# A change to a kernel

A Trainium2 kernel in raw Bass. Each change is traced through the code before it is run; then its result is given, and at the end why.

## The inputs

From the reference program:

~~~python
kernel_name = 'mk_vit_tower_d1_tok_img512_r4_0f24f9'
~~~

The reference program's inputs, by name, type and shape:

~~~text
x: float32 [64, 3, 196, 196]
L0_tok_W: float32 [128, 588]
L0_tok_b: float32 [128]
L0_tok_token: float32 [1, 128]
L0_tok_pos: float32 [197, 128]
L0_attn_Wk: float32 [128, 128]
L0_attn_bk: float32 [128]
L0_attn_Wv: float32 [128, 128]
L0_attn_bv: float32 [128]
L0_attn_Wq: float32 [128, 128]
L0_attn_bq: float32 [128]
L0_attn_Wo: float32 [128, 128]
L0_attn_bo: float32 [128]
L0_ffn_r_w1: float32 [128, 32]
L0_ffn_r_b1: float32 [32]
L0_ffn_r_w2: float32 [32, 3]
L0_ffn_r_b2: float32 [3]
L0_ffn_wq0: float32 [128, 128]
L0_ffn_wk0: float32 [128, 128]
L0_ffn_wv0: float32 [128, 128]
L0_ffn_wo0: float32 [128, 128]
L0_ffn_wq1: float32 [128, 128]
L0_ffn_wk1: float32 [128, 64]
L0_ffn_wv1: float32 [128, 64]
L0_ffn_wo1: float32 [128, 128]
L0_ffn_wq2: float32 [128, 128]
L0_ffn_wk2: float32 [128, 16]
L0_ffn_wv2: float32 [128, 16]
L0_ffn_wo2: float32 [128, 128]
~~~

## The kernel

This version passes the check below. Parts that the changes do not touch are left out, as marked.

~~~python
from contextlib import ExitStack
import concourse.bass as bass
from concourse import mybir
B, C, H, P, D = 64, 3, 196, 14, 128
N = H // P
S = N * N + 1
T = (S + 1) // 2
SP = 2 * T
IN = C * P * P
HEADS, DK = 8, 16
KV = (8, 4, 1)
ROWS = C * P
SHIFTS = 3
STEPS = (P + SHIFTS - 1) // SHIFTS
KROWS = SHIFTS * ROWS
WIDE = (N - 1) * P + STEPS
LR, DECAY, EPS = 0.1, 0.9, 1e-05
RING = 4
SPLIT = 4
BIAS_ROW = 96
CHUNK = 2 * SP
F32 = mybir.dt.float32
F32R = mybir.dt.float32r
I32 = mybir.dt.int32
ALU = mybir.AluOpType
ACT = mybir.ActivationFunctionType
AX = mybir.AxisListType
class Image:
    def __init__(self, round_, ring):
        self.round, self.ring = round_, ring
    @property
    def i(self):
        return self.round * RING + self.ring
    def back(self, lag):
        return Image(self.round + (self.ring - lag) // RING, (self.ring - lag) % RING)
    def exists(self):
        return not isinstance(self.round, int) or 0 <= self.i < B
    def has(self, earlier):
        return not isinstance(self.round, int) or self.i >= earlier
def run_slots(engine, slot, lag):
    for n in range(2 * RING):
        slot(Image(n // RING, n % RING))
    with engine.Fori(2, B // RING) as turn:
        for u in range(RING):
            slot(Image(turn, u))
    for n in range(B, B + lag):
        slot(Image(n // RING, n % RING))
def two(ap):
    return ap.rearrange("p (t e) -> p t e", t=2)
def prepare(nc, keep, ins):
    with ExitStack() as ctx:
        sb = lambda name, shape, dt=F32: ctx.enter_context(nc.sbuf_tensor(name, shape, dt))
        sem = lambda name: ctx.enter_context(nc.semaphore(name))
# ... lines 54 to 62 left out
        ps = ctx.enter_context(nc.psum_tensor("prep_ps", [128, 8, 512], F32))
# ... lines 64 to 83 left out
        block = ctx.enter_context(nc.Block())
        @block.sync
        def _(sp):
            for to, of in loads:
                sp.dma_start(to, of).then_inc(loaded, 16)
            sp.wait_ge(loaded, 16 * len(loads))
        @block.gpsimd
        def _(pool):
            ident = keep["ident"]
            nc.gpsimd.memset(ident[:, :], 0.0).then_inc(pool_step, 1)
            nc.gpsimd.iota(steps_i[:, :], pattern=[[1, SP]], base=-1, channel_multiplier=-1).then_inc(pool_step, 1)
            nc.gpsimd.memset(base_t[:, :], DECAY).then_inc(pool_step, 1)
            nc.gpsimd.memset(keep["half"][:, :], -0.5).then_inc(pool_step, 1)
            pool.wait_ge(pool_step, 4)
            nc.gpsimd.affine_select(out=ident[:, :], in_=ident[:, :], compare_op=ALU.not_equal, fill=1.0, base=0,
                                    pattern=[[-1, 128]], channel_multiplier=1).then_inc(pool_step, 1)
            nc.gpsimd.tensor_copy(steps_f[:, :], steps_i[:, :]).then_inc(pool_step, 1)
            pool.wait_ge(pool_step, 6)
            nc.gpsimd.tensor_tensor(power[:, :], base_t[:, :], steps_f[:, :], ALU.pow).then_inc(pool_step, 1)
            pool.wait_ge(pool_step, 7)
            nc.gpsimd.tensor_scalar(power[:, :], power[:, :], LR, None, ALU.mult).then_inc(pool_step, 1)
            pool.wait_ge(pool_step, 8)
            nc.gpsimd.affine_select(out=keep["mask"][:, 0:SP], in_=power[:, :], compare_op=ALU.is_ge, fill=0.0,
                                    base=-1, pattern=[[1, SP]], channel_multiplier=-1).then_inc(pool_step, 1)
            pool.wait_ge(pool_step, 9)
            nc.gpsimd.tensor_copy(keep["mask"][:, SP:SP + T], keep["mask"][:, 0:T]).then_inc(pool_step, 1)
        @block.vector
        def _(dve):
            nc.vector.memset(w_perm[:, :, :], 0.0).then_inc(dve_step, 1)
            dve.wait_ge(dve_step, 1)
            dve.wait_ge(loaded, 16 * len(loads))
            for g in range(SHIFTS):
                for s in range(STEPS):
                    if g * STEPS + s < P:
                        src = w_rows[:, :].rearrange("h (r j) -> h r j", j=P)[:, :, g * STEPS + s]
                        last = nc.vector.tensor_copy(w_perm[:, s, g * ROWS:(g + 1) * ROWS], src)
            last.then_inc(dve_step, 1)
            nc.vector.tensor_copy(bv_wide[:, :], bv_col[:, :].to_broadcast([D, T])).then_inc(dve_step, 1)
            for i, n in enumerate(KV):
                rep = HEADS // n
                sets = keep["sets"][:, i * 4 * D:(i + 1) * 4 * D].rearrange("p (w e) -> p w e", w=4)
                nc.vector.tensor_copy(sets[:, 0, :].rearrange("p (d h) -> p d h", d=DK),
                                      raw[i][0][:, :].rearrange("p (h d) -> p d h", d=DK))
                for g in range(rep):
                    nc.vector.tensor_copy(
                        sets[:, 1, :].rearrange("p (d r g) -> p d r g", d=DK, g=rep)[:, :, :, g],
                        raw[i][1][:, :].rearrange("p (r d) -> p d r", d=DK))
                    nc.vector.tensor_copy(
                        sets[:, 2, :].rearrange("p (r g d) -> p r g d", d=DK, g=rep)[:, :, g, :],
                        raw[i][2][:, :].rearrange("p (r d) -> p r d", d=DK))
                last = nc.vector.tensor_copy(sets[:, 3, :], raw[i][3][:, :])
            last.then_inc(dve_step, 1)
            dve.wait_ge(pe_step, 1)
            nc.vector.tensor_scalar(keep["add_t"][:, 1:S], ps[:, 6, 1:S], b_col[:, :], None, ALU.add)
            nc.vector.tensor_tensor(keep["add_t"][:, 0:1], ps[:, 6, 0:1], token_col[:, :], ALU.add).then_inc(dve_step, 1)
        @block.tensor
        def _(pe):
            pe.wait_ge(pool_step, 10)
            pe.wait_ge(dve_step, 3)
            pe.wait_ge(loaded, 16 * len(loads))
            ident = keep["ident"]
            nc.tensor.transpose(ps[:, 6, 0:T], pos_rows[:, 0, :], ident[0:T, 0:T])
            nc.tensor.transpose(ps[:, 6, T:S], pos_rows[0:S - T, 1, :], ident[0:S - T, 0:S - T]).then_inc(pe_step, 1)
            nc.tensor.transpose(ps[:, 5, 0:D], wv[:, :], ident[:, :]).then_inc(pe_step, 1)
            for s in range(STEPS):
                last = nc.tensor.transpose(ps[:, s, 0:D], w_perm[:, s, :], ident[:, :])
            last.then_inc(pe_step, 1)
            pe.wait_ge(act_step, 1)
            nc.tensor.matmul(ps[:, 7, 0:D], wv_t[:, :], wo[:, :], start=True, stop=True).then_inc(pe_step, 1)
            pe.wait_ge(act_step, 3)
            nc.tensor.matmul(ps[0:T, 7, 0:D], bv_wide[:, :], wo[:, :], start=True, stop=True).then_inc(pe_step, 1)
        @block.scalar
        def _(act):
            act.wait_ge(pe_step, 2)
            nc.scalar.activation(wv_t[:, :], ps[:, 5, 0:D], ACT.Copy).then_inc(act_step, 1)
            act.wait_ge(pe_step, 3)
            nc.scalar.activation(keep["w_tok"][:, :, :], ps[:, 0:STEPS, 0:D], ACT.Copy).then_inc(act_step, 1)
            act.wait_ge(pe_step, 4)
            nc.scalar.activation(keep["wvo"][:, :], ps[:, 7, 0:D], ACT.Copy).then_inc(act_step, 1)
            act.wait_ge(pe_step, 5)
            nc.scalar.activation(keep["bvo"][:, 0, :], ps[0:T, 7, 0:D], ACT.Copy)
            nc.scalar.activation(keep["bvo"][:, 1, :], ps[0:T, 7, 0:D], ACT.Copy).then_inc(act_step, 1)
def first(nc, keep, image):
    with ExitStack() as ctx:
        sb = lambda name, shape, dt=F32: ctx.enter_context(nc.sbuf_tensor(name, shape, dt))
        sem = lambda name: ctx.enter_context(nc.semaphore(name))
        ident, add_t, x2t, h1, sums = (keep[k] for k in ("ident", "add_t", "x2t", "h1", "sums"))
# ... lines 171 to 181 left out
        ps = ctx.enter_context(nc.psum_tensor("ps", [128, 8, 512], F32))
        TOK, ROW, XT1, QK, VV, SC, OUT, XT2 = range(8)
# ... lines 184 to 188 left out
        qk_done, v_done, qk_ready, v_ready = (sem(x) for x in ("qk_done", "v_done", "qk_ready", "v_ready"))
# ... lines 190 to 192 left out
        IMG_DMAS = 16 * SHIFTS * C
        LAG = 6
        block = ctx.enter_context(nc.Block())
        def h1_of(b):
            return two(h1[:, bass.ds(b.i * 2 * D, 2 * D)])
        @block.sync
        def _(sp):
            sp.wait_ge(set_up, 1)
            def slot(b):
                if not b.exists():
                    return
                if b.has(RING):
                    sp.wait_ge(patches_done, b.i - RING + 1)
                for g in range(SHIFTS):
                    for c in range(C):
                        x0 = g * STEPS
                        cols = min(WIDE, H - x0)
                        src = image[bass.ds(b.i, 1), c, :, x0:x0 + cols].rearrange("a (i p) w -> (a p) i w", p=P)
                        r0 = g * ROWS + c * P
                        sp.dma_start(img[b.ring][r0:r0 + P, :, 0:cols], src).then_inc(img_in[b.ring], 16)
            run_slots(sp, slot, 0)
# ... lines 214 to 366 left out
        @block.gpsimd
        def _(pool):
            def slot(n):
                b = n.back(5)
                if b.exists():
                    pool.wait_ge(var2_done, b.i + 1)
                    nc.gpsimd.tensor_tensor(rstd2[:, :], var2[:, :], keep["half"][:, :], ALU.pow).then_inc(rstd2_done, 1)
                b = n.back(1)
                if b.exists():
                    pool.wait_ge(var1_done, b.i + 1)
                    nc.gpsimd.tensor_tensor(rstd1[:, :], var1[:, :], keep["half"][:, :], ALU.pow).then_inc(rstd1_done, 1)
            run_slots(pool, slot, LAG)
        @block.scalar
        def _(act):
            act.wait_ge(set_up, 1)
            def slot(n):
                b = n.back(6)
                if b.exists():
                    act.wait_ge(turned2, b.i + 1)
                    nc.scalar.activation(x2t[:, bass.ds(b.i * SP, S)], ps[:, XT2, 0:S], ACT.Copy,
                                         accum_out=sums[:, bass.ds(b.i, 1)]).then_inc(x2t_ready, 1)
                b = n.back(3)
                if b.exists():
                    act.wait_ge(qk_done, b.i + 1)
                    if b.has(1):
                        act.wait_ge(scores_done, b.i)
                    nc.scalar.activation(qkt[:, 0, :], ps[:, QK, 0:SP], ACT.Identity, bias=keep["bq"][:, :])
                    nc.scalar.activation(qkt[:, 1, :], ps[:, QK, SP:2 * SP], ACT.Identity,
                                         bias=keep["bk"][:, :]).then_inc(qk_ready, 1)
                b = n.back(2)
                if b.exists():
                    act.wait_ge(turned1, b.i + 1)
                    if b.has(1):
                        act.wait_ge(v_done, b.i)
                    nc.scalar.activation(x1t[:, 0:S], ps[:, XT1, 0:S], ACT.Copy).then_inc(x1t_ready, 1)
            run_slots(act, slot, LAG)
def route(nc, keep):
    with ExitStack() as ctx:
        sb = lambda name, shape, dt=F32: ctx.enter_context(nc.sbuf_tensor(name, shape, dt))
        sem = lambda name: ctx.enter_context(nc.semaphore(name))
        HID, K = D // 4, len(KV)
        mean = sb("mean", [D, B])
        hidden = sb("hidden", [HID, B])
        logits, e, prob = sb("logits", [B, K]), sb("e", [B, K]), sb("prob_r", [B, K])
        nmax, total, rtotal = sb("nmax", [B, 1]), sb("total", [B, 1]), sb("rtotal", [B, 1])
        best12, not0, is2 = sb("best12", [B, 1]), sb("not0", [B, 1]), sb("is2", [B, 1])
        choice = sb("choice_col", [B, 128])
        ps = ctx.enter_context(nc.psum_tensor("route_ps", [128, 3, 512], F32))
        v, p, a = sem("route_v"), sem("route_p"), sem("route_a")
        block = ctx.enter_context(nc.Block())
        @block.vector
        def _(dve):
            nc.vector.memset(choice[:, :], 0.0)
            nc.vector.tensor_scalar(mean[:, :], keep["sums"][:, :], 1.0 / S, None, ALU.mult).then_inc(v, 1)
            dve.wait_ge(p, 1)
            nc.vector.tensor_scalar(hidden[:, :], ps[0:HID, 0, 0:B], keep["r_b1"][:, :], 0.0,
                                    ALU.add, ALU.max).then_inc(v, 1)
            dve.wait_ge(p, 2)
            nc.vector.tensor_tensor(logits[:, :], ps[0:B, 1, 0:K], keep["r_b2"][:, :], ALU.add).then_inc(v, 1)
            dve.wait_ge(v, 3)
            nc.vector.tensor_reduce(nmax[:, :], logits[:, :], AX.X, ALU.max, negate=True).then_inc(v, 1)
            dve.wait_ge(a, 1)
            nc.vector.reciprocal(rtotal[:, :], total[:, :]).then_inc(v, 1)
            dve.wait_ge(v, 5)
            nc.vector.tensor_scalar(prob[:, :], e[:, :], rtotal[:, :], None, ALU.mult).then_inc(v, 1)
            dve.wait_ge(v, 6)
            nc.vector.tensor_tensor(best12[:, :], prob[:, 1:2], prob[:, 2:3], ALU.max)
            nc.vector.tensor_tensor(is2[:, :], prob[:, 2:3], prob[:, 1:2], ALU.is_gt).then_inc(v, 1)
            dve.wait_ge(v, 7)
            nc.vector.tensor_tensor(not0[:, :], prob[:, 0:1], best12[:, :], ALU.is_lt).then_inc(v, 1)
            dve.wait_ge(v, 8)
            nc.vector.tensor_scalar(choice[:, 0:1], is2[:, :], 1.0, not0[:, :], ALU.add, ALU.mult).then_inc(v, 1)
            dve.wait_ge(p, 3)
            nc.vector.tensor_copy(keep["choice"][:, :], ps[0:1, 2, 0:B]).then_inc(v, 1)
        @block.scalar
        def _(act):
            act.wait_ge(v, 4)
            nc.scalar.activation(e[:, :], logits[:, :], ACT.Exp, bias=nmax[:, :], accum_out=total[:, :]).then_inc(a, 1)
        @block.tensor
        def _(pe):
            pe.wait_ge(v, 1)
            nc.tensor.matmul(ps[0:HID, 0, 0:B], keep["r_w1"][:, :], mean[:, :], start=True, stop=True).then_inc(p, 1)
            pe.wait_ge(v, 2)
            nc.tensor.matmul(ps[0:B, 1, 0:K], hidden[:, :], keep["r_w2"][:, :], start=True, stop=True).then_inc(p, 1)
            pe.wait_ge(v, 9)
            nc.tensor.transpose(ps[:, 2, 0:B], choice[:, :], keep["ident"][0:B, 0:B]).then_inc(p, 1)
def second(nc, keep, out):
    with ExitStack() as ctx:
        sb = lambda name, shape, dt=F32: ctx.enter_context(nc.sbuf_tensor(name, shape, dt))
        sem = lambda name: ctx.enter_context(nc.semaphore(name))
        ident, x2t, h1 = (keep[k] for k in ("ident", "x2t", "h1"))
        x_in = [sb(f"x_in{j}", [D, SP]) for j in range(RING)]
        w_in = [sb(f"w_in{j}", [D, 4, D]) for j in range(RING)]
        q_stack = [sb(f"q_stack{j}", [BIAS_ROW + 2, HEADS, SP], F32R) for j in range(RING)]
        k_stack = [sb(f"k_stack{j}", [BIAS_ROW + 2, HEADS, SP], F32R) for j in range(RING)]
        qk_hi = [sb(f"qk_hi{j}", [D, 2 * SP], F32R) for j in range(2)]
        qk_lo = [sb(f"qk_lo{j}", [D, 2 * SP], F32R) for j in range(2)]
        v_ones = [sb(f"v_ones{j}", [T, 2, HEADS, 2 * DK]) for j in range(2)]
        top = sb("top", [T, 2, HEADS])
        top_halves = sb("top_halves", [T, 2, 128])
        top_rows = [sb(f"top_rows{j}", [2 * HEADS, SP], F32R) for j in range(2)]
        prob = sb("prob", [T, 4, CHUNK])
# ... lines 469 to 473 left out
        ps = ctx.enter_context(nc.psum_tensor("ps2", [128, 8, 512], F32))
        QK, VT, M0, E0, MIX, FIN = 0, 1, 2, 4, 6, 7
        set_up = sem("set_up2")
        x_loaded = [sem(f"x_loaded{j}") for j in range(RING)]
        w_loaded = [sem(f"w_loaded{j}") for j in range(RING)]
        stacked = [sem(f"stacked{j}") for j in range(RING)]
        top_in = [sem(f"top_in{j}") for j in range(RING)]
        stored = [sem(f"stored{j}") for j in range(RING)]
        qk_done, hi_ready, lo_ready = sem("qk_done2"), sem("hi_ready"), sem("lo_ready")
        v_done, v_ready = sem("v_done2"), sem("v_ready2")
        m_done, m_read, top_done, split_hi, split_done = (sem(x) for x in ("m_done", "m_read", "top_done", "split_hi", "split_done"))
        top_turned, top_ready = sem("top_turned"), sem("top_ready")
        e_done, exp_done, pv_done = sem("e_done"), sem("exp_done"), sem("pv_done")
        mix_ready, mix_rowed, rsum_done, mixed_ready = (sem(x) for x in ("mix_ready", "mix_rowed", "rsum_done", "mixed_ready"))
        mixed_turned, mixed_t_ready, fin_done, h2_ready = (sem(x) for x in ("mixed_turned", "mixed_t_ready", "fin_done", "h2_ready"))
        STACK_DMAS = 16 * 2 * SPLIT
        LAG = 3
        block = ctx.enter_context(nc.Block())
        def keys(kt):
            return T if kt == 0 else S - T
        @block.sync
        def _(sp):
            sp.wait_ge(set_up, 1)
            def fetch(b):
                choice = sp.value_load(keep["choice"][0:1, bass.ds(b.i, 1)], min_val=0, max_val=len(KV) - 1)
                first_column = sp.snap(choice * 4 * D)
                if b.has(RING):
                    sp.wait_ge(v_done, b.i - RING + 1)
                sp.dma_start(x_in[b.ring][:, :], x2t[:, bass.ds(b.i * SP, SP)]).then_inc(x_loaded[b.ring], 16)
                if b.has(RING):
                    sp.wait_ge(fin_done, b.i - RING + 1)
                sp.dma_start(w_in[b.ring][:, :, :].rearrange("p w e -> p (w e)"),
                             keep["sets"][:, bass.ds(first_column, 4 * D)]).then_inc(w_loaded[b.ring], 16)
            def slot(n):
                b = n
                if b.exists():
                    fetch(b)
                    sp.wait_ge(hi_ready, b.i + 1)
                    hi, lo = qk_hi[b.ring % 2], qk_lo[b.ring % 2]
                    for half, qs, ks in ((hi, (0, 1), (0, 2)), (lo, (2, 3), (1, 3))):
                        if half is lo:
                            sp.wait_ge(lo_ready, b.i + 1)
                        for to, at, groups in ((q_stack, 0, qs), (k_stack, SP, ks)):
                            for s in groups:
                                sp.dma_start(to[b.ring][s * DK:(s + 1) * DK, :, :].bitcast(F32),
                                             half[:, at:at + SP].bitcast(F32)).then_inc(stacked[b.ring], 16)
                b = n.back(1)
                if b.exists():
                    sp.wait_ge(top_ready, b.i + 1)
                    sp.dma_start(q_stack[b.ring][BIAS_ROW:BIAS_ROW + 2, :, :].bitcast(F32),
                                 top_rows[b.ring % 2][:, :].bitcast(F32)).then_inc(top_in[b.ring], 16)
                b = n.back(3)
                if b.exists():
                    sp.wait_ge(h2_ready, b.i + 1)
                    for t in range(2):
                        sp.dma_start(out[bass.ds(b.i, 1), t * T:t * T + keys(t), :].rearrange("a s e -> (a s) e"),
                                     h2[b.ring % 2][0:keys(t), t, :]).then_inc(stored[b.ring], 16)
            run_slots(sp, slot, LAG)
            for j in range(RING):
                sp.wait_ge(stored[j], 32 * B // RING)
        @block.tensor
        def _(pe):
            pe.wait_ge(set_up, 1)
            def project_qk(b):
                pe.wait_ge(x_loaded[b.ring], 16 * (b.round + 1))
                pe.wait_ge(w_loaded[b.ring], 16 * (b.round + 1))
                if b.has(1):
                    pe.wait_ge(lo_ready, b.i)
                nc.tensor.matmul(ps[:, QK, 0:SP], w_in[b.ring][:, 0, :], x_in[b.ring][:, :], start=True, stop=True)
                nc.tensor.matmul(ps[:, QK, SP:2 * SP], w_in[b.ring][:, 1, :], x_in[b.ring][:, :],
                                 start=True, stop=True).then_inc(qk_done, 1)
            def project_v(b):
                if b.has(1):
                    pe.wait_ge(top_ready, b.i)
                for t in range(2):
                    last = nc.tensor.matmul(ps[0:T, VT, t * D:(t + 1) * D], x_in[b.ring][:, t * T:(t + 1) * T],
                                            w_in[b.ring][:, 2, :], start=True, stop=True)
                last.then_inc(v_done, 1)
            def max_scores(b, c):
                if c == 0:
                    pe.wait_ge(stacked[b.ring], STACK_DMAS * (b.round + 1))
                if b.has(1) or c >= 2:
                    pe.wait_ge(m_read, 8 * b.i + c - 1)
                qt = c // 4
                for j in range(2):
                    h = 2 * (c % 4) + j
                    last = nc.tensor.matmul(ps[0:T, M0 + c % 2, j * SP:(j + 1) * SP],
                                            q_stack[b.ring][0:BIAS_ROW, h, qt * T:(qt + 1) * T],
                                            k_stack[b.ring][0:BIAS_ROW, h, :], start=True, stop=True)
                last.then_inc(m_done, 1)
            def key_scores(b, c):
                if c == 0:
                    pe.wait_ge(top_in[b.ring], 16 * (b.round + 1))
                if b.has(1) or c >= 2:
                    pe.wait_ge(exp_done, 8 * b.i + c - 1)
                kt = (c // 2) % 2
                for j in range(2):
                    h = 4 * (c // 4) + 2 * (c % 2) + j
                    last = nc.tensor.matmul(ps[0:T, E0 + c % 2, j * SP:(j + 1) * SP],
                                            k_stack[b.ring][:, h, kt * T:(kt + 1) * T],
                                            q_stack[b.ring][:, h, :], start=True, stop=True)
                last.then_inc(e_done, 1)
            def mix_values(b, g, kt):
                if g == 0 and kt == 0:
                    pe.wait_ge(v_ready, b.i + 1)
                    if b.has(1):
                        pe.wait_ge(mix_ready, b.i)
                pe.wait_ge(exp_done, 8 * b.i + 4 * g + 2 * kt + 2)
                for j in range(4):
                    c = 4 * g + 2 * kt + j // 2
                    last = nc.tensor.matmul(ps[32 * j:32 * j + 32, MIX, g * SP:(g + 1) * SP],
                                            v_ones[b.ring % 2][0:keys(kt), kt, 4 * g + j, :],
                                            prob[0:keys(kt), c % 4, (j % 2) * SP:(j % 2 + 1) * SP],
                                            start=(kt == 0), stop=(kt == 1))
                last.then_inc(pv_done, 1)
            def turn_top(b):
                pe.wait_ge(split_done, b.i + 1)
                pe.wait_ge(v_ready, b.i + 1)
                for t in range(2):
                    last = nc.tensor.transpose(ps[:, VT, t * T:(t + 1) * T], top_halves[:, t, :], ident[0:T, 0:T])
                last.then_inc(top_turned, 1)
            def row_mix(b):
                pe.wait_ge(mix_ready, b.i + 1)
                if b.has(1):
# ... lines 598 to 602 left out
                last.then_inc(mix_rowed, 1)
            def turn_mixed(b):
                pe.wait_ge(mixed_ready, b.i + 1)
                for t in range(2):
                    last = nc.tensor.transpose(ps[:, FIN, t * T:(t + 1) * T], mixed[:, t, :], ident[0:T, 0:T])
                last.then_inc(mixed_turned, 1)
            def project_out(b):
                pe.wait_ge(mixed_t_ready, b.i + 1)
                for t in range(2):
                    last = nc.tensor.matmul(ps[0:T, FIN, t * D:(t + 1) * D], mixed_t[:, t * T:(t + 1) * T],
                                            w_in[b.ring][:, 3, :], start=True, stop=True)
                last.then_inc(fin_done, 1)
            def slot(n):
                now, maxed, mixing, ending = n, n.back(1), n.back(2), n.back(3)
                plan = [
                    (project_qk, now), (max_scores, maxed, 0), (max_scores, maxed, 1),
                    (key_scores, mixing, 0), (key_scores, mixing, 1), (max_scores, maxed, 2),
                    (row_mix, ending), (max_scores, maxed, 3), (key_scores, mixing, 2), (key_scores, mixing, 3),
                    (max_scores, maxed, 4), (mix_values, mixing, 0, 0), (max_scores, maxed, 5),
                    (key_scores, mixing, 4), (key_scores, mixing, 5), (max_scores, maxed, 6),
                    (mix_values, mixing, 0, 1), (max_scores, maxed, 7), (turn_mixed, ending),
                    (key_scores, mixing, 6), (key_scores, mixing, 7), (turn_top, maxed),
                    (mix_values, mixing, 1, 0), (project_v, now), (project_out, ending), (mix_values, mixing, 1, 1),
                ]
                for step, b, *which in plan:
                    if b.exists():
                        step(b, *which)
            run_slots(pe, slot, LAG)
        @block.vector
        def _(dve):
            nc.vector.memset(top_halves[:, :, :], 0.0)
            for j in range(2):
                nc.vector.memset(v_ones[j][:, :, :, DK:], 1.0)
            for j in range(RING):
                nc.vector.memset(q_stack[j][SPLIT * DK:BIAS_ROW, :, :].bitcast(F32), 0.0)
                nc.vector.memset(k_stack[j][SPLIT * DK:BIAS_ROW, :, :].bitcast(F32), 0.0)
                last = nc.vector.memset(k_stack[j][BIAS_ROW:, :, :].bitcast(F32), 1.0)
            last.then_inc(set_up, 1)
            def low_halves(b):
                dve.wait_ge(hi_ready, b.i + 1)
                if b.has(2):
                    e = b.back(2)
                    dve.wait_ge(stacked[e.ring], STACK_DMAS * (e.round + 1))
                nc.vector.tensor_tensor(qk_lo[b.ring % 2][:, :], ps[:, QK, 0:2 * SP],
                                        qk_hi[b.ring % 2][:, :].bitcast(F32), ALU.subtract).then_inc(lo_ready, 1)
            def maximum(b, c):
                dve.wait_ge(m_done, 8 * b.i + c + 1)
                cols = ps[0:T, M0 + c % 2, 0:CHUNK].rearrange("p (h s) -> p h s", h=2)[:, :, 0:S]
                nc.vector.tensor_reduce(top[:, c // 4, 2 * (c % 4):2 * (c % 4) + 2], cols, AX.X, ALU.max,
                                        negate=True).then_inc(m_read, 1)
            def split_top(b):
                dve.wait_ge(m_read, 8 * b.i + 8)
                if b.has(1):
                    dve.wait_ge(top_turned, b.i)
                nc.vector.tensor_copy(top_halves[:, :, 0:HEADS].bitcast(F32R), top[:, :, :]).then_inc(split_hi, 1)
                dve.wait_ge(split_hi, b.i + 1)
                nc.vector.tensor_tensor(top_halves[:, :, HEADS:2 * HEADS], top[:, :, :], top_halves[:, :, 0:HEADS],
                                        ALU.subtract).then_inc(split_done, 1)
            def normalise(b):
                dve.wait_ge(mix_rowed, b.i + 1)
                view = ps[0:T, FIN, :].rearrange("p (x c) -> p x c", c=2 * DK)
                nc.vector.reciprocal(rsum[:, :], view[:, :, DK]).then_inc(rsum_done, 1)
                dve.wait_ge(rsum_done, b.i + 1)
                if b.has(1):
                    dve.wait_ge(mixed_turned, b.i)
                nc.vector.tensor_tensor(mixed[:, :, :].rearrange("p t (x c) -> p (t x) c", c=DK), view[:, :, 0:DK],
                                        rsum[:, :].unsqueeze(2).to_broadcast([T, 16, DK]),
                                        ALU.mult).then_inc(mixed_ready, 1)
            def finish(b):
                dve.wait_ge(fin_done, b.i + 1)
                if b.has(2):
                    e = b.back(2)
                    dve.wait_ge(stored[e.ring], 32 * (e.round + 1))
                nc.vector.tensor_tensor(h2[b.ring % 2][:, :, :], two(ps[0:T, FIN, 0:2 * D]),
                                        two(h1[:, bass.ds(b.i * 2 * D, 2 * D)]), ALU.add).then_inc(h2_ready, 1)
            def slot(n):
                now, maxed, ending = n, n.back(1), n.back(3)
                plan = [(maximum, maxed, 0), (low_halves, now), (maximum, maxed, 1), (maximum, maxed, 2),
                        (normalise, ending)]
                plan += [(maximum, maxed, c) for c in range(3, 8)]
                plan += [(split_top, maxed), (finish, ending)]
                for step, b, *which in plan:
                    if b.exists():
                        step(b, *which)
            run_slots(dve, slot, LAG)
        @block.scalar
        def _(act):
            act.wait_ge(set_up, 1)
            def high_halves(b):
                act.wait_ge(qk_done, b.i + 1)
                if b.has(2):
                    e = b.back(2)
                    act.wait_ge(stacked[e.ring], STACK_DMAS * (e.round + 1))
                nc.scalar.activation(qk_hi[b.ring % 2][:, :], ps[:, QK, 0:2 * SP], ACT.Copy).then_inc(hi_ready, 1)
            def exponent(b, c):
                act.wait_ge(e_done, 8 * b.i + c + 1)
                if b.has(1) or c >= 4:
                    act.wait_ge(pv_done, 4 * b.i + c // 2 - 1)
                nc.scalar.activation(prob[:, c % 4, :], ps[0:T, E0 + c % 2, 0:CHUNK], ACT.Exp,
                                     scale=DK ** -0.5).then_inc(exp_done, 1)
            def keep_mix(b):
                act.wait_ge(pv_done, 4 * (b.i + 1))
                if b.has(1):
                    act.wait_ge(mix_rowed, b.i)
                nc.scalar.activation(mix[:, :, :].rearrange("p g s -> p (g s)"), ps[:, MIX, 0:2 * SP],
                                     ACT.Copy).then_inc(mix_ready, 1)
            def keep_mixed_t(b):
                act.wait_ge(mixed_turned, b.i + 1)
                if b.has(1):
                    act.wait_ge(fin_done, b.i)
                nc.scalar.activation(mixed_t[:, :], ps[:, FIN, 0:SP], ACT.Copy).then_inc(mixed_t_ready, 1)
            def top_row(b):
                act.wait_ge(top_turned, b.i + 1)
                if b.has(2):
                    e = b.back(2)
                    act.wait_ge(top_in[e.ring], 16 * (e.round + 1))
                nc.scalar.activation(top_rows[b.ring % 2][:, :], ps[0:2 * HEADS, VT, 0:SP], ACT.Copy).then_inc(top_ready, 1)
            def keep_v(b):
                act.wait_ge(v_done, b.i + 1)
                if b.has(2):
                    act.wait_ge(pv_done, 4 * (b.i - 1))
                nc.scalar.activation(v_ones[b.ring % 2][:, :, :, 0:DK],
                                     ps[0:T, VT, 0:2 * D].rearrange("p (t h d) -> p t h d", t=2, d=DK),
                                     ACT.Copy).then_inc(v_ready, 1)
            def slot(n):
                now, maxed, mixing, ending = n, n.back(1), n.back(2), n.back(3)
                plan = [(keep_mix, ending), (high_halves, now)]
                plan += [(exponent, mixing, c) for c in range(6)]
                plan += [(keep_mixed_t, ending), (exponent, mixing, 6), (exponent, mixing, 7),
                         (top_row, maxed), (keep_v, now)]
                for step, b, *which in plan:
                    if b.exists():
                        step(b, *which)
            run_slots(act, slot, LAG)
def build(nc, ins, out):
    with ExitStack() as whole:
        sb = lambda name, shape, dt=F32: whole.enter_context(nc.sbuf_tensor(name, shape, dt))
        keep = {
            "ident": sb("ident", [128, 128]),
            "r_w1": sb("r_w1", [D, D // 4]), "r_b1": sb("r_b1", [D // 4, 1]),
            "r_w2": sb("r_w2", [D // 4, len(KV)]), "r_b2": sb("r_b2", [B, len(KV)]),
            "sets": sb("sets", [D, len(KV) * 4 * D]),
            "x2t": sb("x2t", [D, B * SP]), "h1": sb("h1", [T, B * 2 * D]),
            "sums": sb("sums", [D, B]), "choice": sb("choice", [1, B], I32),
        }
        with ExitStack() as part:
            sb = lambda name, shape: part.enter_context(nc.sbuf_tensor(name, shape, F32))
# ... lines 750 to 755 left out
            }
            prepare(nc, keep, ins)
            first(nc, keep, ins["x"])
        route(nc, keep)
        second(nc, keep, out)
INPUTS = ["x", "L0_tok_W", "L0_tok_b", "L0_tok_token", "L0_tok_pos",
          "L0_attn_Wk", "L0_attn_bk", "L0_attn_Wv", "L0_attn_bv", "L0_attn_Wq", "L0_attn_bq", "L0_attn_Wo", "L0_attn_bo",
# ... lines 763 to 766 left out
def kernel(**inputs):
# ... lines 768 to 772 left out
    for name in INPUTS:
        a = np.ascontiguousarray(inputs[name])
        arrays[f"in_{name}"] = a
        ins[name] = nc.dram_tensor(f"in_{name}", a.shape, mybir.dt.from_np(a.dtype), kind="ExternalInput").ap()
    out = nc.dram_tensor("out", (B, S, D), F32, kind="ExternalOutput").ap()
# ... lines 778 to 780 left out
~~~

## The check

Each version is built for the chip and then run in the instruction-level simulator with its race detector on. The run must end, and the outputs must be finite and agree with the reference within bounds. A version can fail by a data race, a semaphore race, a deadlock, NaN or inf, wrong values, a read of memory that it has not written, or a refusal by the build. The simulator fills memory that was never written with NaN and refuses most reads of bytes that still belong to an earlier tile.

## Change 1, to the kernel above

~~~diff
--- before.py
+++ after.py
@@ -17,7 +17,7 @@
 LR, DECAY, EPS = 0.1, 0.9, 1e-05
 RING = 4
 SPLIT = 4
-BIAS_ROW = 96
+BIAS_ROW = SPLIT * DK + 2
 CHUNK = 2 * SP
 F32 = mybir.dt.float32
 F32R = mybir.dt.float32r
@@ -438,6 +438,11 @@
             nc.vector.tensor_scalar(choice[:, 0:1], is2[:, :], 1.0, not0[:, :], ALU.add, ALU.mult).then_inc(v, 1)
             dve.wait_ge(p, 3)
             nc.vector.tensor_copy(keep["choice"][:, :], ps[0:1, 2, 0:B]).then_inc(v, 1)
+        @block.gpsimd
+        def _(pool):
+            for j in range(RING):
+                nc.gpsimd.memset(keep["stack"][j][SPLIT * DK:, :, 0, :].bitcast(F32), 0.0)
+                nc.gpsimd.memset(keep["stack"][j][SPLIT * DK:, :, 1, :].bitcast(F32), 1.0)
         @block.scalar
         def _(act):
             act.wait_ge(v, 4)
@@ -454,13 +459,11 @@
     with ExitStack() as ctx:
         sb = lambda name, shape, dt=F32: ctx.enter_context(nc.sbuf_tensor(name, shape, dt))
         sem = lambda name: ctx.enter_context(nc.semaphore(name))
-        ident, x2t, h1 = (keep[k] for k in ("ident", "x2t", "h1"))
+        ident, x2t, h1, stack = (keep[k] for k in ("ident", "x2t", "h1", "stack"))
         x_in = [sb(f"x_in{j}", [D, SP]) for j in range(RING)]
-        w_in = [sb(f"w_in{j}", [D, 4, D]) for j in range(RING)]
-        q_stack = [sb(f"q_stack{j}", [BIAS_ROW + 2, HEADS, SP], F32R) for j in range(RING)]
-        k_stack = [sb(f"k_stack{j}", [BIAS_ROW + 2, HEADS, SP], F32R) for j in range(RING)]
-        qk_hi = [sb(f"qk_hi{j}", [D, 2 * SP], F32R) for j in range(2)]
-        qk_lo = [sb(f"qk_lo{j}", [D, 2 * SP], F32R) for j in range(2)]
+        w_in = [sb(f"w_in{j}", [D, 3, D]) for j in range(RING)]
+        wo_in = [sb(f"wo_in{j}", [D, D]) for j in range(2)]
+        qk = [sb(f"qk{j}", [D, 4, SP], F32R) for j in range(2)]
         v_ones = [sb(f"v_ones{j}", [T, 2, HEADS, 2 * DK]) for j in range(2)]
         top = sb("top", [T, 2, HEADS])
         top_halves = sb("top_halves", [T, 2, 128])
@@ -474,77 +477,85 @@
         ps = ctx.enter_context(nc.psum_tensor("ps2", [128, 8, 512], F32))
         QK, VT, M0, E0, MIX, FIN = 0, 1, 2, 4, 6, 7
         set_up = sem("set_up2")
-        x_loaded = [sem(f"x_loaded{j}") for j in range(RING)]
-        w_loaded = [sem(f"w_loaded{j}") for j in range(RING)]
+        x_copied, w_copied, wo_copied = sem("x_copied"), sem("w_copied"), sem("wo_copied")
         stacked = [sem(f"stacked{j}") for j in range(RING)]
         top_in = [sem(f"top_in{j}") for j in range(RING)]
         stored = [sem(f"stored{j}") for j in range(RING)]
         qk_done, hi_ready, lo_ready = sem("qk_done2"), sem("hi_ready"), sem("lo_ready")
         v_done, v_ready = sem("v_done2"), sem("v_ready2")
-        m_done, m_read, top_done, split_hi, split_done = (sem(x) for x in ("m_done", "m_read", "top_done", "split_hi", "split_done"))
+        m_done, m_read, split_hi, split_done = (sem(x) for x in ("m_done", "m_read", "split_hi", "split_done"))
         top_turned, top_ready = sem("top_turned"), sem("top_ready")
         e_done, exp_done, pv_done = sem("e_done"), sem("exp_done"), sem("pv_done")
         mix_ready, mix_rowed, rsum_done, mixed_ready = (sem(x) for x in ("mix_ready", "mix_rowed", "rsum_done", "mixed_ready"))
         mixed_turned, mixed_t_ready, fin_done, h2_ready = (sem(x) for x in ("mixed_turned", "mixed_t_ready", "fin_done", "h2_ready"))
-        STACK_DMAS = 16 * 2 * SPLIT
-        LAG = 3
+        STACK_DMAS = 16 * SPLIT
+        LAG = 4
         block = ctx.enter_context(nc.Block())
         def keys(kt):
             return T if kt == 0 else S - T
+        @block.gpsimd
+        def _(pool):
+            def weights_of(b):
+                choice = pool.value_load(keep["choice"][0:1, bass.ds(b.i, 1)], min_val=0, max_val=len(KV) - 1)
+                return pool.snap(choice * 4 * D)
+            def copy_in(b):
+                first_column = weights_of(b)
+                if b.has(RING):
+                    pool.wait_ge(v_done, b.i - RING + 1)
+                nc.gpsimd.tensor_copy(w_in[b.ring][:, :, :].rearrange("p w e -> p (w e)"),
+                                      keep["sets"][:, bass.ds(first_column, 3 * D)]).then_inc(w_copied, 1)
+                nc.gpsimd.tensor_copy(x_in[b.ring][:, :], x2t[:, bass.ds(b.i * SP, SP)]).then_inc(x_copied, 1)
+            def copy_wo(b):
+                first_column = weights_of(b)
+                if b.has(2):
+                    pool.wait_ge(fin_done, b.i - 1)
+                nc.gpsimd.tensor_copy(wo_in[b.ring % 2][:, :],
+                                      keep["sets"][:, bass.ds(first_column + 3 * D, D)]).then_inc(wo_copied, 1)
+            def slot(n):
+                if n.exists():
+                    copy_in(n)
+                b = n.back(3)
+                if b.exists():
+                    copy_wo(b)
+            run_slots(pool, slot, 3)
         @block.sync
         def _(sp):
             sp.wait_ge(set_up, 1)
-            def fetch(b):
-                choice = sp.value_load(keep["choice"][0:1, bass.ds(b.i, 1)], min_val=0, max_val=len(KV) - 1)
-                first_column = sp.snap(choice * 4 * D)
-                if b.has(RING):
-                    sp.wait_ge(v_done, b.i - RING + 1)
-                sp.dma_start(x_in[b.ring][:, :], x2t[:, bass.ds(b.i * SP, SP)]).then_inc(x_loaded[b.ring], 16)
-                if b.has(RING):
-                    sp.wait_ge(fin_done, b.i - RING + 1)
-                sp.dma_start(w_in[b.ring][:, :, :].rearrange("p w e -> p (w e)"),
-                             keep["sets"][:, bass.ds(first_column, 4 * D)]).then_inc(w_loaded[b.ring], 16)
             def slot(n):
                 b = n
                 if b.exists():
-                    fetch(b)
-                    sp.wait_ge(hi_ready, b.i + 1)
-                    hi, lo = qk_hi[b.ring % 2], qk_lo[b.ring % 2]
-                    for half, qs, ks in ((hi, (0, 1), (0, 2)), (lo, (2, 3), (1, 3))):
-                        if half is lo:
-                            sp.wait_ge(lo_ready, b.i + 1)
-                        for to, at, groups in ((q_stack, 0, qs), (k_stack, SP, ks)):
-                            for s in groups:
-                                sp.dma_start(to[b.ring][s * DK:(s + 1) * DK, :, :].bitcast(F32),
-                                             half[:, at:at + SP].bitcast(F32)).then_inc(stacked[b.ring], 16)
-                b = n.back(1)
+                    sp.wait_ge(lo_ready, b.i + 1)
+                    for s, (q_half, k_half) in enumerate(((0, 2), (0, 3), (1, 2), (1, 3))):
+                        sp.dma_start(stack[b.ring][s:SPLIT * DK:SPLIT, :, :, :].bitcast(F32),
+                                     qk[b.ring % 2][:, q_half:k_half + 1:k_half - q_half, :].bitcast(F32)
+                                     ).then_inc(stacked[b.ring], 16)
+                b = n.back(2)
                 if b.exists():
                     sp.wait_ge(top_ready, b.i + 1)
-                    sp.dma_start(q_stack[b.ring][BIAS_ROW:BIAS_ROW + 2, :, :].bitcast(F32),
+                    sp.dma_start(stack[b.ring][BIAS_ROW:BIAS_ROW + 2, :, 0, :].bitcast(F32),
                                  top_rows[b.ring % 2][:, :].bitcast(F32)).then_inc(top_in[b.ring], 16)
-                b = n.back(3)
+                b = n.back(5)
                 if b.exists():
                     sp.wait_ge(h2_ready, b.i + 1)
                     for t in range(2):
                         sp.dma_start(out[bass.ds(b.i, 1), t * T:t * T + keys(t), :].rearrange("a s e -> (a s) e"),
                                      h2[b.ring % 2][0:keys(t), t, :]).then_inc(stored[b.ring], 16)
-            run_slots(sp, slot, LAG)
+            run_slots(sp, slot, LAG + 1)
             for j in range(RING):
                 sp.wait_ge(stored[j], 32 * B // RING)
         @block.tensor
         def _(pe):
             pe.wait_ge(set_up, 1)
             def project_qk(b):
-                pe.wait_ge(x_loaded[b.ring], 16 * (b.round + 1))
-                pe.wait_ge(w_loaded[b.ring], 16 * (b.round + 1))
+                pe.wait_ge(x_copied, b.i + 1)
+                pe.wait_ge(w_copied, b.i + 1)
                 if b.has(1):
                     pe.wait_ge(lo_ready, b.i)
                 nc.tensor.matmul(ps[:, QK, 0:SP], w_in[b.ring][:, 0, :], x_in[b.ring][:, :], start=True, stop=True)
                 nc.tensor.matmul(ps[:, QK, SP:2 * SP], w_in[b.ring][:, 1, :], x_in[b.ring][:, :],
                                  start=True, stop=True).then_inc(qk_done, 1)
             def project_v(b):
-                if b.has(1):
-                    pe.wait_ge(top_ready, b.i)
+                pe.wait_ge(top_ready, b.i + 1)
                 for t in range(2):
                     last = nc.tensor.matmul(ps[0:T, VT, t * D:(t + 1) * D], x_in[b.ring][:, t * T:(t + 1) * T],
                                             w_in[b.ring][:, 2, :], start=True, stop=True)
@@ -558,8 +569,8 @@
                 for j in range(2):
                     h = 2 * (c % 4) + j
                     last = nc.tensor.matmul(ps[0:T, M0 + c % 2, j * SP:(j + 1) * SP],
-                                            q_stack[b.ring][0:BIAS_ROW, h, qt * T:(qt + 1) * T],
-                                            k_stack[b.ring][0:BIAS_ROW, h, :], start=True, stop=True)
+                                            stack[b.ring][0:BIAS_ROW, h, 0, qt * T:(qt + 1) * T],
+                                            stack[b.ring][0:BIAS_ROW, h, 1, :], start=True, stop=True)
                 last.then_inc(m_done, 1)
             def key_scores(b, c):
                 if c == 0:
@@ -570,25 +581,27 @@
                 for j in range(2):
                     h = 4 * (c // 4) + 2 * (c % 2) + j
                     last = nc.tensor.matmul(ps[0:T, E0 + c % 2, j * SP:(j + 1) * SP],
-                                            k_stack[b.ring][:, h, kt * T:(kt + 1) * T],
-                                            q_stack[b.ring][:, h, :], start=True, stop=True)
+                                            stack[b.ring][:, h, 1, kt * T:(kt + 1) * T],
+                                            stack[b.ring][:, h, 0, :], start=True, stop=True)
                 last.then_inc(e_done, 1)
-            def mix_values(b, g, kt):
-                if g == 0 and kt == 0:
+            def mix_values(b, g):
+                if g == 0:
                     pe.wait_ge(v_ready, b.i + 1)
                     if b.has(1):
                         pe.wait_ge(mix_ready, b.i)
-                pe.wait_ge(exp_done, 8 * b.i + 4 * g + 2 * kt + 2)
-                for j in range(4):
-                    c = 4 * g + 2 * kt + j // 2
-                    last = nc.tensor.matmul(ps[32 * j:32 * j + 32, MIX, g * SP:(g + 1) * SP],
-                                            v_ones[b.ring % 2][0:keys(kt), kt, 4 * g + j, :],
-                                            prob[0:keys(kt), c % 4, (j % 2) * SP:(j % 2 + 1) * SP],
-                                            start=(kt == 0), stop=(kt == 1))
+                pe.wait_ge(exp_done, 8 * b.i + 4 * g + 4)
+                for kt in range(2):
+                    for j in range(4):
+                        c = 2 * kt + j // 2
+                        last = nc.tensor.matmul(ps[32 * j:32 * j + 32, MIX, g * SP:(g + 1) * SP],
+                                                v_ones[b.ring % 2][0:keys(kt), kt, 4 * g + j, :],
+                                                prob[0:keys(kt), c, (j % 2) * SP:(j % 2 + 1) * SP],
+                                                start=(kt == 0), stop=(kt == 1))
                 last.then_inc(pv_done, 1)
             def turn_top(b):
                 pe.wait_ge(split_done, b.i + 1)
-                pe.wait_ge(v_ready, b.i + 1)
+                if b.has(1):
+                    pe.wait_ge(v_ready, b.i)
                 for t in range(2):
                     last = nc.tensor.transpose(ps[:, VT, t * T:(t + 1) * T], top_halves[:, t, :], ident[0:T, 0:T])
                 last.then_inc(top_turned, 1)
@@ -608,21 +621,21 @@
                 last.then_inc(mixed_turned, 1)
             def project_out(b):
                 pe.wait_ge(mixed_t_ready, b.i + 1)
+                pe.wait_ge(wo_copied, b.i + 1)
                 for t in range(2):
                     last = nc.tensor.matmul(ps[0:T, FIN, t * D:(t + 1) * D], mixed_t[:, t * T:(t + 1) * T],
-                                            w_in[b.ring][:, 3, :], start=True, stop=True)
+                                            wo_in[b.ring % 2][:, :], start=True, stop=True)
                 last.then_inc(fin_done, 1)
             def slot(n):
-                now, maxed, mixing, ending = n, n.back(1), n.back(2), n.back(3)
+                now, maxed, topped, mixing, ending = n, n.back(1), n.back(2), n.back(3), n.back(4)
                 plan = [
-                    (project_qk, now), (max_scores, maxed, 0), (max_scores, maxed, 1),
-                    (key_scores, mixing, 0), (key_scores, mixing, 1), (max_scores, maxed, 2),
-                    (row_mix, ending), (max_scores, maxed, 3), (key_scores, mixing, 2), (key_scores, mixing, 3),
-                    (max_scores, maxed, 4), (mix_values, mixing, 0, 0), (max_scores, maxed, 5),
-                    (key_scores, mixing, 4), (key_scores, mixing, 5), (max_scores, maxed, 6),
-                    (mix_values, mixing, 0, 1), (max_scores, maxed, 7), (turn_mixed, ending),
-                    (key_scores, mixing, 6), (key_scores, mixing, 7), (turn_top, maxed),
-                    (mix_values, mixing, 1, 0), (project_v, now), (project_out, ending), (mix_values, mixing, 1, 1),
+                    (project_qk, now), (mix_values, ending, 1), (max_scores, maxed, 0), (key_scores, mixing, 0),
+                    (max_scores, maxed, 1), (key_scores, mixing, 1), (turn_top, topped), (max_scores, maxed, 2),
+                    (row_mix, ending), (key_scores, mixing, 2), (max_scores, maxed, 3), (key_scores, mixing, 3),
+                    (project_v, topped), (max_scores, maxed, 4), (key_scores, mixing, 4),
+                    (max_scores, maxed, 5), (mix_values, mixing, 0), (turn_mixed, ending), (key_scores, mixing, 5),
+                    (max_scores, maxed, 6), (key_scores, mixing, 6), (project_out, ending),
+                    (max_scores, maxed, 7), (key_scores, mixing, 7),
                 ]
                 for step, b, *which in plan:
                     if b.exists():
@@ -632,19 +645,12 @@
         def _(dve):
             nc.vector.memset(top_halves[:, :, :], 0.0)
             for j in range(2):
-                nc.vector.memset(v_ones[j][:, :, :, DK:], 1.0)
-            for j in range(RING):
-                nc.vector.memset(q_stack[j][SPLIT * DK:BIAS_ROW, :, :].bitcast(F32), 0.0)
-                nc.vector.memset(k_stack[j][SPLIT * DK:BIAS_ROW, :, :].bitcast(F32), 0.0)
-                last = nc.vector.memset(k_stack[j][BIAS_ROW:, :, :].bitcast(F32), 1.0)
+                last = nc.vector.memset(v_ones[j][:, :, :, DK:], 1.0)
             last.then_inc(set_up, 1)
             def low_halves(b):
                 dve.wait_ge(hi_ready, b.i + 1)
-                if b.has(2):
-                    e = b.back(2)
-                    dve.wait_ge(stacked[e.ring], STACK_DMAS * (e.round + 1))
-                nc.vector.tensor_tensor(qk_lo[b.ring % 2][:, :], ps[:, QK, 0:2 * SP],
-                                        qk_hi[b.ring % 2][:, :].bitcast(F32), ALU.subtract).then_inc(lo_ready, 1)
+                nc.vector.tensor_tensor(qk[b.ring % 2][:, 1::2, :], two(ps[:, QK, 0:2 * SP]),
+                                        qk[b.ring % 2][:, 0::2, :].bitcast(F32), ALU.subtract).then_inc(lo_ready, 1)
             def maximum(b, c):
                 dve.wait_ge(m_done, 8 * b.i + c + 1)
                 cols = ps[0:T, M0 + c % 2, 0:CHUNK].rearrange("p (h s) -> p h s", h=2)[:, :, 0:S]
@@ -676,11 +682,10 @@
                 nc.vector.tensor_tensor(h2[b.ring % 2][:, :, :], two(ps[0:T, FIN, 0:2 * D]),
                                         two(h1[:, bass.ds(b.i * 2 * D, 2 * D)]), ALU.add).then_inc(h2_ready, 1)
             def slot(n):
-                now, maxed, ending = n, n.back(1), n.back(3)
+                now, maxed, ending = n, n.back(1), n.back(4)
                 plan = [(maximum, maxed, 0), (low_halves, now), (maximum, maxed, 1), (maximum, maxed, 2),
-                        (normalise, ending)]
-                plan += [(maximum, maxed, c) for c in range(3, 8)]
-                plan += [(split_top, maxed), (finish, ending)]
+                        (maximum, maxed, 3), (normalise, ending), (maximum, maxed, 4), (maximum, maxed, 5),
+                        (maximum, maxed, 6), (maximum, maxed, 7), (split_top, maxed), (finish, ending)]
                 for step, b, *which in plan:
                     if b.exists():
                         step(b, *which)
@@ -693,15 +698,17 @@
                 if b.has(2):
                     e = b.back(2)
                     act.wait_ge(stacked[e.ring], STACK_DMAS * (e.round + 1))
-                nc.scalar.activation(qk_hi[b.ring % 2][:, :], ps[:, QK, 0:2 * SP], ACT.Copy).then_inc(hi_ready, 1)
+                nc.scalar.activation(qk[b.ring % 2][:, 0::2, :], two(ps[:, QK, 0:2 * SP]), ACT.Copy).then_inc(hi_ready, 1)
             def exponent(b, c):
                 act.wait_ge(e_done, 8 * b.i + c + 1)
-                if b.has(1) or c >= 4:
-                    act.wait_ge(pv_done, 4 * b.i + c // 2 - 1)
+                if c >= 4:
+                    act.wait_ge(pv_done, 2 * b.i + 1)
+                elif b.has(1):
+                    act.wait_ge(pv_done, 2 * b.i)
                 nc.scalar.activation(prob[:, c % 4, :], ps[0:T, E0 + c % 2, 0:CHUNK], ACT.Exp,
                                      scale=DK ** -0.5).then_inc(exp_done, 1)
             def keep_mix(b):
-                act.wait_ge(pv_done, 4 * (b.i + 1))
+                act.wait_ge(pv_done, 2 * (b.i + 1))
                 if b.has(1):
                     act.wait_ge(mix_rowed, b.i)
                 nc.scalar.activation(mix[:, :, :].rearrange("p g s -> p (g s)"), ps[:, MIX, 0:2 * SP],
@@ -720,16 +727,16 @@
             def keep_v(b):
                 act.wait_ge(v_done, b.i + 1)
                 if b.has(2):
-                    act.wait_ge(pv_done, 4 * (b.i - 1))
+                    act.wait_ge(pv_done, 2 * (b.i - 1))
                 nc.scalar.activation(v_ones[b.ring % 2][:, :, :, 0:DK],
                                      ps[0:T, VT, 0:2 * D].rearrange("p (t h d) -> p t h d", t=2, d=DK),
                                      ACT.Copy).then_inc(v_ready, 1)
             def slot(n):
-                now, maxed, mixing, ending = n, n.back(1), n.back(2), n.back(3)
-                plan = [(keep_mix, ending), (high_halves, now)]
-                plan += [(exponent, mixing, c) for c in range(6)]
-                plan += [(keep_mixed_t, ending), (exponent, mixing, 6), (exponent, mixing, 7),
-                         (top_row, maxed), (keep_v, now)]
+                now, topped, mixing, ending = n, n.back(2), n.back(3), n.back(4)
+                plan = [(high_halves, now), (keep_mix, ending), (exponent, mixing, 0), (exponent, mixing, 1),
+                        (top_row, topped), (exponent, mixing, 2), (exponent, mixing, 3), (keep_v, topped),
+                        (exponent, mixing, 4), (keep_mixed_t, ending), (exponent, mixing, 5),
+                        (exponent, mixing, 6), (exponent, mixing, 7)]
                 for step, b, *which in plan:
                     if b.exists():
                         step(b, *which)
@@ -756,6 +763,8 @@
             }
             prepare(nc, keep, ins)
             first(nc, keep, ins["x"])
+        keep["stack"] = [whole.enter_context(nc.sbuf_tensor(f"stack{j}", [BIAS_ROW + 2, HEADS, 2, SP], F32R))
+                         for j in range(RING)]
         route(nc, keep)
         second(nc, keep, out)
 INPUTS = ["x", "L0_tok_W", "L0_tok_b", "L0_tok_token", "L0_tok_pos",
~~~

### Trace

**Step 1. The diff in order.**
- `BIAS_ROW` becomes 4*16+2 = 66, so a stack has 68 rows.
- `route` gains a GpSimd block that fills rows 64..67 of `keep["stack"][j]`.
- `q_stack`/`k_stack` merge into `stack` [68, 8, 2, 198]. `qk_hi`/`qk_lo` merge into `qk` [128, 4, 198]. `w_in` shrinks to three matrices, and `wo_in` (ring 2) is new.
- `x_loaded`/`w_loaded` give way to `x_copied`, `w_copied`, `wo_copied`; `STACK_DMAS` becomes 64 and `LAG` 4.
- GpSimd copies inputs. SP sends four stack DMAs, then the top rows (lag 2), then the stores (lag 5).
- PE: score operands, `mix_values` (two increments per image), `turn_top`, `project_v`, `project_out` and the plan change.
- DVE loses the stack memsets and one `stacked` wait; the ACT waits on `pv_done` and its plan change.
- `build` allocates the stacks before `route`.

**Step 2. Bias rows.** GpSimd writes index 0 to 0.0 and index 1 to 1.0 for rows 64..67, SBUF only, starting at partition 64. `max_scores` contracts rows 0..65: rows 64 and 65 add 0*1. `key_scores` contracts 0..67: rows 66 and 67 add top_hi*1 + top_lo*1. Every row is written before use. The memsets carry no increment and `second` has no wait for them. Could they be unordered with it? They precede the end of `route`'s `nc.Block()`; the final `keep["choice"]` copy crosses the same boundary with no wait on its increment. The barrier itself is not printed, and the Trainium skill does not say how a Block ends. The dependence is the same kind that `choice` already needs.

**Step 3. Stack contents.** The slices `q_half:k_half+1:k_half-q_half` give indices (0,2), (0,3), (1,2), (1,3). ACT writes 0::2 (q hi, k hi) and DVE writes 1::2 (q lo, k lo), so the four products are hi·hi, hi·lo, lo·hi, lo·lo. Source partitions are p = 8d+h by `"p (d h)"`. The destination walks d (16 partitions s, s+4, …), then h, half and column; both sides have 128*2*198 elements in that order. The step of 4 partitions is in dim 0, as the Trainium skill's DMA page requires. The four DMAs take partitions congruent to s mod 4, so they are disjoint and fill 0..63. 4*16 = 64 matches `STACK_DMAS`.

**Step 4. Can SP overwrite a stack still being read?** Image n uses the slot of image n-4. SP waits `lo_ready` n+1. DVE runs `maximum(n-1,0)` before `low_halves(n)`, and that waits on `m_done` from PE slot n. The last `key_scores(n-4,7)` is in PE slot n-1. The skill's TensorE page says matmuls complete in program order, so the reads have ended. For n=4, image 0's keys run in slot 3; for n=63, image 59's in slot 62. The top DMA for b follows `turn_top(b)` in PE slot b+2, later than the keys of b-4 in slot b-1. It touches rows 66..67 while `max_scores` stops at 65.

**Step 5. The removed DVE wait on `stacked`.** `low_halves(b)` still waits `hi_ready` b+1. ACT raises that only after `act.wait_ge(stacked[e.ring], STACK_DMAS * (e.round + 1))` for b-2, so `qk[b%2]` has been read. The wait is inherited through ACT. `stacked` for b+4 also starts only after PE has consumed b's count, by the chain in step 4, so the counts do not mix.

**Step 6. GpSimd copies.** `copy_in(n)` waits `v_done` n-3, hence `project_v(n-4)`, the last reader of `x_in` and `w_in`; `project_qk(n-4)` came before. `copy_wo(b)` waits `fin_done` b-1, hence `project_out(b-2)`. PE waits `x_copied`, `w_copied` and `wo_copied` at b+1. The largest source column is 2*512+384+128 = 1536, the width of `sets`. The operands are SBUF, legal for GpSimd. `x2t`'s column 197 is written in no printed line, but the earlier DMA carried it into the same matmul. Register use of 24 traced `snap` calls cannot be decided from the page.

**Step 7. PSUM.** VT: `turn_top(b)` waits `v_ready` b, `project_v(b)` waits `top_ready` b+1, `keep_v(b)` waits `v_done`. MIX: each group runs kt=0 on four quadrants, then kt=1, so no start clears an open sum; group 1 leaves group 0's data. `mix_values(b+1,0)` waits `mix_ready` b+1. QK is read by ACT, then by DVE, and rewritten after `lo_ready`. E0 and M0 keep their counts. `row_mix`'s FIN wait is left out.

**Step 8. `prob` and `v_ones`.** Chunks 4..7 overwrite slots 0..3 only after `pv_done` 2b+1; chunks 0..3 of b wait 2b. `c = 2 * kt + j // 2` equals the old c%4. `keep_v(b)` waits 2(b-1), the end of `mix_values(b-2,1)`, so ring 2 holds.

**Step 9. A cycle among the queues?** In slot n, PE's `mix_values(n-4,1)` needs exponents of ACT slot n-1. `turn_top(n-2)` needs DVE's slot n-1 split. `project_v(n-2)` needs `top_row`, which of this slot's key chunks needs only 0 and 1, issued earlier. `mix_values(n-3,0)` needs exponent 3; `keep_v` needs `project_v`, issued before it. Exponent 4 needs that mix, and key 6 comes after it. `turn_mixed` needs `normalise`, which stands before `maximum` 4; PE's max 5 needs only `maximum` 3. `project_out` needs `keep_mixed_t`, after exponent 4, and `wo_copied` from GpSimd slot n-1. GpSimd's `copy_in(n)` needs PE slot n-2 only. SP's slot n-1 waits on `top_ready` and `h2_ready` of slots n-1 and n-2. No edge points forward.

**Step 10. Ends of loops.** PE, DVE and ACT run to n=67 for lag 4, SP to 68 for lag 5, GpSimd to 66 for lag 3. In the loop n≥8, so back(5) is at least 3. The final store count 32*64/4 = 512 per ring is met.

**Step 11. Space.** Each stack is 8*2*198*4 = 12672 bytes, equal to the old pair; `qk` equals the four old halves. Weights fall from 8192 to 6144+1024. There is no growth.

**Step 12. Forecast.** No fault follows from the printed lines. The riskiest access is the stack DMA over a slot read by `key_scores(n-4)`, closed by `maximum(n-1,0)` standing before `low_halves(n)`. Remaining doubt rests on the Block boundary and builder limits. A pass is expected.

Verdict before the run: it passes the check (chance of passing: 77 in 100).

### Result

The version failed with a data race.

~~~text
RaceCondition: Single-core race (core 0)
WRITE(top) without proper synchronization with prior op READ(top) which is DVE instruction #1297, but this WRITE is only synchronized with DVE instructions through #1296.
Prior Instruction I-3945 : DVE TensorTensor wait:S[split_hi]>=1 out=[dt.float32@top_halves_set+8:[[256, 99], [128, 2], [1, 8]]] in=[dt.float32@top_set:[[16, 99], [1, 16]], dt.float32@top_halves_set:[[256, 99], [128, 2], [1, 8]]] op=AluOpType.subtract  update:S[split_done]++1
Current Instruction I-3947 : DVE TensorReduce wait:S[m_done]>=9 out=[dt.float32@top_set:[[16, 99], [1, 2]]] in=[dt.float32@ps2_set+1024:[[4096, 99], [198, 2], [1, 197]]] op=AluOpType.max axis=AxisListType.X negate=True  update:S[m_read]++1
~~~

## Trying a fix

The prior READ, DVE #1297 (I-3945, `split_hi` >=1), is image 0's subtract in `split_top`. The current WRITE, I-3947 (`m_done` >=9 = 8*1+0+1), is `maximum(1,0)`, ordered only through #1296. Both touch `top`. Before the change, PE's `turn_top(0)` in slot 1 waited for `split_done` 1 ahead of `max_scores(1,0)` in slot 2, so `m_done` 9 carried that completion. The new PE plan puts `turn_top` on `topped`, behind chunks 0 and 1 of the next image's `max_scores`, so `m_done` 9 no longer covers the subtract, and DVE queue order alone does not. A repair must order `maximum(b,0)` after `split_done` b; waiting there keeps the new plan, and chunks 1 to 7 follow it. `rsum` stays ordered through `mixed_ready`, `turn_mixed` and the next `row_mix`.

~~~diff
--- before.py
+++ after.py
@@ -653,4 +653,6 @@
                                         qk[b.ring % 2][:, 0::2, :].bitcast(F32), ALU.subtract).then_inc(lo_ready, 1)
             def maximum(b, c):
+                if c == 0 and b.has(1):
+                    dve.wait_ge(split_done, b.i)
                 dve.wait_ge(m_done, 8 * b.i + c + 1)
                 cols = ps[0:T, M0 + c % 2, 0:CHUNK].rearrange("p (h s) -> p h s", h=2)[:, :, 0:S]
~~~

For image 1 the wait asks `split_done` >= 1, the increment of the very subtract named in the message; for image b it asks b. That subtract stands earlier in the DVE queue and needs nothing from later DVE work, so no cycle arises, and later increments follow the wait. No space is added. The remaining risk is a second race hidden in later slots, chiefly around the left-out lines of `row_mix`; a pass is likely. Chance of passing: 85 in 100.

The patched version passed the check.

The run confirms that a wait for `split_done` before chunk 0 of `maximum` clears this race and that no other fault appears in the simulator; the patched version was not run on a chip. It cures the fault: the wait supplies an order that the change had removed. It gives up only a possible overlap of the subtract with the next image's first `maximum`; the change stays whole. The wait is not the only possible repair, although the try says that a repair must order `maximum(b,0)` after `split_done` b. With two `top` buffers used in turn, the write would have to follow only the subtract of image b-2, and `turn_top(b-2)` ahead of `max_scores(b,0)` carries that order in the new plan (not run).

## Why change 1 failed

The rule comes from the message: a write to `top` must be ordered after the earlier read by proper synchronization, even when both are DVE instructions.

Chip harm is unclear (not run): the Trainium skill's PSUM page calls the VectorE queue strict FIFO and its VectorE page measures a stale same-engine read-after-write, while the order missing here is that of a write after a read.

The trace in hindsight. No step visited `top`. Step 1 listed `turn_top` and the PE plan change without naming the buffer whose reuse depended on them. Step 7 followed `turn_top` only through VT ("`turn_top(b)` waits `v_ready` b"), and step 9 used "`turn_top(n-2)` needs DVE's slot n-1 split" only to look for a cycle. Its use as a carrier of order was not asked about, so step 12's "No fault follows from the printed lines" went too far.

The printed lines show it: `max_scores` waits only `stacked` and `m_read`, `m_read` is raised before the subtract, and `top` is a single buffer. Step 5 did this kind of inheritance check for `qk`, and it holds.

To carry over. When a step such as `turn_top` moves to a later place or lag, list every wait it carried into later increments on its queue, and check that each reused buffer, read and rewritten on the same engine included, is still ordered by a wait, either its own or one carried through another queue, or by an explicit drain or barrier.
